# A change to a kernel

A Trainium2 kernel in Tile for eight cores. Each change is traced through the code before it is run; then its result is given, and at the end why.

## The reference

~~~python
import numpy as np
import jax
import jax.numpy as jnp
def _softmax(x, axis=-1):
    return jax.nn.softmax(x, axis=axis)
def _gelu(x):
    return jax.nn.gelu(x, approximate=True)
def _silu(x):
    return jax.nn.silu(x)
def _sigmoid(x):
    return jax.nn.sigmoid(x)
def _layernorm(x, axis=-1, eps=1e-05):
    m = jnp.mean(x, axis=axis, keepdims=True)
    v = jnp.var(x, axis=axis, keepdims=True)
    return (x - m) / jnp.sqrt(v + eps)
def _scatter_add(tgt, idx, src, axis=0):
    return tgt.at[idx].add(src)
def _segment_sum(src, seg, n):
    return jax.ops.segment_sum(src, seg, n)
kernel_name = 'mk_flamingo_gated_d1_seqx_r4_1cbab5'
def setup_float32(seed: int=0):
    np.random.seed(seed)
    _w = jnp.asarray
    def _rec_inputs():
        import jax
        import jax.numpy as jnp
        _rk = jax.random.key(0)
        x = -0.0002928 + 1 * jax.random.normal(jax.random.fold_in(_rk, 1), (2, 1024, 256), jnp.float32)
        _lenS = 1024 - jax.random.randint(jax.random.fold_in(_rk, 7), (2,), 0, max(1, 1024 // 4) + 1, jnp.int32)
        _lenS2 = 64 - jax.random.randint(jax.random.fold_in(_rk, 8), (2,), 0, max(1, 64 // 4) + 1, jnp.int32)
        _ctx_1024P = jax.random.normal(jax.random.fold_in(_rk, 11), (2, 16, 256), jnp.float32)
        _ctx_1024c = jax.random.dirichlet(jax.random.fold_in(_rk, 511), 0.3 * jnp.ones((16,), jnp.float32), (2, 64))
        _ctx_1024t = jnp.einsum('bsk,bkd->bsd', _ctx_1024c, _ctx_1024P)
        _ctx_1024t = _ctx_1024t * jax.lax.rsqrt(jnp.mean(jnp.square(_ctx_1024t)) + 1e-12) * 0.953939
        ctx_1024 = -1.39393e-06 + 0.999914 * (_ctx_1024t + 0.3 * jax.random.normal(jax.random.fold_in(_rk, 611), (2, 64, 256), jnp.float32))
        _g = jax.random.normal(jax.random.fold_in(_rk, 9001), (2, 1), jnp.float32)
        _g = jnp.sign(_g) * jnp.maximum(jnp.abs(_g), 1.0) + (_g == 0) * 1.0
        g_xattn = _g[0]
        g_ffn = _g[1]
        return (x, ctx_1024, g_xattn, g_ffn)
    x, ctx_1024, g_xattn, g_ffn = _rec_inputs()
    def _L0_xattn_setup():
        import jax, jax.numpy as jnp
        import numpy as np
        B, N, D_MODEL, H, DH = (2, 512, 256, 16, 64)
        SCALE = DH ** (-0.5)
        key = jax.random.key(0)
        ks = jax.random.split(key, 6)
        def lin(k, fan_in, shape):
            return jax.random.normal(k, shape, dtype=jnp.float32) / np.sqrt(fan_in)
        return {'x': jax.random.normal(ks[0], (B, N, D_MODEL), dtype=jnp.float32), 'context': jax.random.normal(ks[1], (B, N, D_MODEL), dtype=jnp.float32), 'Wq': lin(ks[2], D_MODEL, (D_MODEL, H * DH)), 'Wk': lin(ks[3], D_MODEL, (D_MODEL, H * DH)), 'Wv': lin(ks[4], D_MODEL, (D_MODEL, H * DH)), 'Wo': lin(ks[5], H * DH, (H * DH, D_MODEL)), 'bo': jnp.zeros((D_MODEL,), dtype=jnp.float32)}
    _L0_xattn_all = _L0_xattn_setup()
    _L0_xattn_in = {k: v for k, v in _L0_xattn_all.items() if k in ('Wq', 'Wk', 'Wv', 'Wo', 'bo')}
    del _L0_xattn_all
    def _L0_ffn_setup():
        import jax, jax.numpy as jnp
        import numpy as np
        B, T, H = (8, 512, 256)
        F = 1024
        E = 8
        TOP_K = 2
        key = jax.random.key(0)
        ks = jax.random.split(key, 6)
        s_h = 1.0 / np.sqrt(H)
        s_f = 1.0 / np.sqrt(F)
        return {'hidden_states': jax.random.normal(ks[0], (B, T, H), dtype=jnp.float32), 'gate_w': jax.random.uniform(ks[1], (H, E), minval=-s_h, maxval=s_h, dtype=jnp.float32), 'w1': jax.random.uniform(ks[2], (E, H, F), minval=-s_h, maxval=s_h, dtype=jnp.float32), 'b1': jax.random.uniform(ks[3], (E, F), minval=-s_h, maxval=s_h, dtype=jnp.float32), 'w2': jax.random.uniform(ks[4], (E, F, H), minval=-s_f, maxval=s_f, dtype=jnp.float32), 'b2': jax.random.uniform(ks[5], (E, H), minval=-s_f, maxval=s_f, dtype=jnp.float32)}
    _L0_ffn_all = _L0_ffn_setup()
    _L0_ffn_in = {k: v for k, v in _L0_ffn_all.items() if k in ('gate_w', 'w1', 'b1', 'w2', 'b2')}
    del _L0_ffn_all
    return {'x': x, 'ctx_1024': ctx_1024, 'g_xattn': g_xattn, 'g_ffn': g_ffn, 'L0_xattn_Wq': _L0_xattn_in['Wq'], 'L0_xattn_Wk': _L0_xattn_in['Wk'], 'L0_xattn_Wv': _L0_xattn_in['Wv'], 'L0_xattn_Wo': _L0_xattn_in['Wo'], 'L0_xattn_bo': _L0_xattn_in['bo'], 'L0_ffn_gate_w': _L0_ffn_in['gate_w'], 'L0_ffn_w1': _L0_ffn_in['w1'], 'L0_ffn_b1': _L0_ffn_in['b1'], 'L0_ffn_w2': _L0_ffn_in['w2'], 'L0_ffn_b2': _L0_ffn_in['b2']}
def reference_float32(x, ctx_1024, g_xattn, g_ffn, L0_xattn_Wq, L0_xattn_Wk, L0_xattn_Wv, L0_xattn_Wo, L0_xattn_bo, L0_ffn_gate_w, L0_ffn_w1, L0_ffn_b1, L0_ffn_w2, L0_ffn_b2):
    import jax
    import jax.numpy as jnp
    def _L0_xattn_ref(x, context, Wq, Wk, Wv, Wo, bo):
        import jax, jax.numpy as jnp
        import numpy as np
        B, N, D_MODEL, H, DH = (2, 512, 256, 16, 64)
        SCALE = DH ** (-0.5)
        b, n, _ = x.shape
        m = context.shape[1]
        q = (x @ Wq).reshape(b, n, H, DH)
        k = (context @ Wk * SCALE).reshape(b, m, H, DH)
        v = (context @ Wv).reshape(b, m, H, DH)
        scores = jnp.einsum('bihd,bjhd->bhij', q, k)
        attn = jax.nn.softmax(scores, axis=-1)
        out = jnp.einsum('bhij,bjhd->bihd', attn, v)
        out = out.reshape(b, n, H * DH)
        return out @ Wo + bo
    def _L0_ffn_ref(hidden_states, gate_w, w1, b1, w2, b2):
        import jax, jax.numpy as jnp
        import numpy as np
        B, T, H = (8, 512, 256)
        F = 1024
        E = 8
        TOP_K = 2
        b, t, h = hidden_states.shape
        seq_rep = hidden_states.mean(axis=1)
        router_logits = seq_rep @ gate_w
        probs = jax.nn.softmax(router_logits.astype(jnp.float32), axis=-1)
        top_w, top_i = jax.lax.top_k(probs, TOP_K)
        top_w = top_w / top_w.sum(axis=-1, keepdims=True)
        top_w = top_w.astype(hidden_states.dtype)
        combine = jnp.zeros((b, E), dtype=hidden_states.dtype)
        combine = combine.at[jnp.arange(b)[:, None], top_i].set(top_w)
        out = jnp.zeros_like(hidden_states)
        for e in range(E):
            hmid = jax.nn.gelu(jnp.einsum('bth,hf->btf', hidden_states, w1[e]) + b1[e], approximate=False)
            y = jnp.einsum('btf,fh->bth', hmid, w2[e]) + b2[e]
            out = out + combine[:, e][:, None, None] * y
        return out
    x = x + jnp.tanh(g_xattn[0]) * _L0_xattn_ref(_layernorm(x, axis=-1), ctx_1024, L0_xattn_Wq, L0_xattn_Wk, L0_xattn_Wv, L0_xattn_Wo, L0_xattn_bo)
    x = x + jnp.tanh(g_ffn[0]) * _L0_ffn_ref(_layernorm(x, axis=-1), L0_ffn_gate_w, L0_ffn_w1, L0_ffn_b1, L0_ffn_w2, L0_ffn_b2)
    return x
_drawn_inputs = setup_float32
def setup_float32(seed=0):
    import zlib
    import numpy as np
    out = dict(_drawn_inputs(seed))
    spreads = {'L0_xattn_bo': (0.0, 0.1)}
    factors = {'L0_ffn_b1': 7.112, 'L0_ffn_b2': 5.272}
    for name, (base, spread) in spreads.items():
        noise = np.random.default_rng([zlib.crc32(name.encode()), seed]).standard_normal(out[name].shape)
        drawn = base * np.exp(spread * noise) if base else spread * noise
        out[name] = jnp.asarray(drawn.astype(out[name].dtype))
    for name, factor in factors.items():
        out[name] = (out[name] * factor).astype(out[name].dtype)
    return out
def setup_inputs():
    return {k: jnp.asarray(v).astype(jnp.bfloat16) for k, v in setup_float32(0).items()}
def reference(**inputs):
    out = reference_float32(**{k: v.astype(jnp.float32) for k, v in inputs.items()})
    return jax.tree.map(lambda v: v.astype(jnp.bfloat16), out)
~~~

## The kernel

This version passes the check below.

~~~python
from contextlib import ExitStack
from concourse import mybir
import concourse.bass as bass
from concourse.libnrt import CoreAddress, get_dma_mask_from_physical, logical_to_physical_core_id
from concourse.masks import make_identity
BF = mybir.dt.bfloat16
F32 = mybir.dt.float32
U32 = mybir.dt.uint32
AF = mybir.ActivationFunctionType
ALU = mybir.AluOpType
AX = mybir.AxisListType
WF = 640
def input_shard_spec():
    return {"x": ("core_a", ("core_b", "hbm"), None), "ctx_1024": ("core_a", None, None)}
def nth_engine(mask, n):
    return [1 << i for i in range(16) if mask >> i & 1][n]
def kernel(tc, ins, outs):
    nc = tc.nc
    V, S, P, T = nc.vector, nc.scalar, nc.gpsimd, nc.tensor
    with (
        tc.sbuf_pool(name="sb", bufs=1) as sb,
        tc.psum_pool(name="ps", bufs=5) as ps,
        tc.psum_pool(name="po", bufs=1) as po,
        nc.allow_low_precision(reason="bf16 probabilities and residual"),
        tc.manual_schedule(),
        ExitStack() as stack,
    ):
        n_ps = [0]
        def bank(dt=F32):
            n_ps[0] += 1
            return ps.tile([128, 512 if dt == F32 else 1024], dt, tag="bank", name=f"bank{n_ps[0]}")
        def tile(shape, dt, name):
            return sb.tile(shape, dt, name=name)
        xt = tile([128, 2, 256], BF, "xt")
        ctx = tile([64, 256], BF, "ctx")
        wq = tile([128, 2, 1024], BF, "wq")
        wk = tile([128, 2, 1024], BF, "wk")
        wv = tile([128, 2, 1024], BF, "wv")
        wo = tile([128, 8, 256], BF, "wo")
        qsrc = ins["L0_xattn_Wq"].rearrange("(c p) f -> p c f", p=128)
        S.preload_act_table_set("natural_log_exp_and_others")
        nc.sync.dma_start(out=xt[:], in_=ins["x"].rearrange("o (t p) d -> p (o t) d", p=128))
        gx = tile([128, 2], BF, "gx")
        ksrc = ins["L0_xattn_Wk"].rearrange("(c p) f -> p c f", p=128)
        nc.sync.dma_start(out=wk[:, :, 0:512], in_=ksrc[:, :, 0:512])
        nc.sync.dma_start(out=ctx[:], in_=ins["ctx_1024"].rearrange("o k d -> (o k) d"))
        nc.sync.dma_start(out=wk[:, :, 512:1024], in_=ksrc[:, :, 512:1024])
        nc.sync.dma_start(out=wq[:, :, 0:512], in_=qsrc[:, :, 0:512])
        nc.sync.dma_start(out=wq[:, :, 512:1024], in_=qsrc[:, :, 512:1024])
        nc.sync.dma_start(out=gx[:, 0:1], in_=ins["g_xattn"][:].unsqueeze(0).broadcast_to([128, 1]))
        bo = tile([1, 256], BF, "bo")
        nc.sync.dma_start(out=bo[:], in_=ins["L0_xattn_bo"][:].unsqueeze(0))
        nc.sync.dma_start(out=wv[:], in_=ins["L0_xattn_Wv"].rearrange("(c p) f -> p c f", p=128))
        nc.sync.dma_start(out=wo[:], in_=ins["L0_xattn_Wo"].rearrange("(c p) f -> p c f", p=128))
        nc.sync.dma_start(out=gx[:, 1:2], in_=ins["g_ffn"][:].unsqueeze(0).broadcast_to([128, 1]))
        cw1 = tile([128, 2], F32, "cw1")
        gate = tile([128, 2, 8], BF, "gate")
        nc.sync.dma_start(out=gate[:], in_=ins["L0_ffn_gate_w"].rearrange("(c p) e -> p c e", p=128))
        b1r = tile([64, 128], BF, "b1r")
        nc.sync.dma_start(out=b1r[:], in_=ins["L0_ffn_b1"].rearrange("e (j p) -> (e j) p", p=128))
        w1p = tile([128, 8, 2, WF], BF, "w1p")
        for e in range(8):
            nc.sync.dma_start(
                out=w1p[:, e], in_=ins["L0_ffn_w1"][e].rearrange("(c p) f -> p c f", p=128)[:, :, 0:WF]
            )
        warm = tile([128, 512], BF, "warm")
        V.memset(warm[:], 0.0)
        ones = tile([128, 128], BF, "ones")
        V.memset(ones[:], 1.0)
        onesf = tile([128, 128], F32, "onesf")
        V.memset(onesf[:], 1.0)
        eps = tile([128, 1], F32, "eps")
        V.memset(eps[:], 1e-5)
        ind2 = tile([128, 2], BF, "ind2")
        V.memset(ind2[:], 0.0)
        V.memset(ind2[0:64, 0:1], 1.0)
        V.memset(ind2[64:128, 1:2], 1.0)
        onesq = tile([128, 128], BF, "onesq")
        V.memset(onesq[:], 1.0 / 256.0)
        mone = tile([128, 2], F32, "mone")
        V.memset(mone[:], -1.0)
        ident = tile([128, 128], BF, "ident")
        make_identity(nc, ident[:])
        pieces = [(0, slice(0, 256)), (1, slice(0, 160)), (1, slice(160, 256))]
        yall = [tile([128, 7, 256], BF, f"yall{t}") for t in range(2)]
        for piece in yall:
            P.memset(piece[:], 0.0)
        lall = tile([1, 4, 8], F32, "lall")
        cc = stack.enter_context(
            tc.collective(
                replica_groups=[list(range(8))], shared_outs=[lall[:, 0:3, :], *(piece[:] for piece in yall)], sems=1 + len(pieces)
            )
        )
        recv = cc.sems
        def dummies(n, cols=512):
            w = bank()
            for _ in range(n):
                T.matmul(w[:, 0:cols], lhsT=warm[:, 0:128], rhs=warm[:, 0:cols], start=True, stop=True)
        dummies(5)
        st1 = tile([128, 2, 6], F32, "st1")
        mv1 = tile([128, 2, 2], F32, "mv1")
        ln1 = tile([128, 2], F32, "ln1")
        rs1 = tile([128, 2], F32, "rs1")
        xn = tile([128, 2, 256], BF, "xn")
        xnT = tile([128, 2, 256], BF, "xnT")
        g2 = tile([128, 2], F32, "g2")
        tg = tile([128, 2], F32, "tg")
        tgbo = tile([128, 256], BF, "tgbo")
        P.memset(tgbo[:], 0.0)
        P.memset(cw1[:], 0.0)
        def tanh_gate(i):
            c = slice(i, i + 1)
            P.tensor_scalar(g2[:, c], gx[:, c], 2.0, 80.0, op0=ALU.mult, op1=ALU.min)
            S.activation(out=g2[:, c], in_=g2[:, c], func=AF.Exp)
            P.tensor_scalar(g2[:, c], g2[:, c], 1.0, None, op0=ALU.add)
            P.tensor_tensor(tg[:, c], g2[:, c], mone[:, c], op=ALU.pow)
            P.tensor_scalar(tg[:, c], tg[:, c], -2.0, 1.0, op0=ALU.mult, op1=ALU.add)
        ctxT = tile([128, 2, 64], BF, "ctxT")
        outp = [(0, slice(0, 256)), (1, slice(0, 128)), (1, slice(128, 256))]
        obank = [po.tile([128, 512], F32, tag=f"obank{n}", name=f"obank{n}") for n in range(3)]
        ob = [obank[n][:, 0 : cols.stop - cols.start] for n, (_, cols) in enumerate(outp)]
        def residual(ns=range(3)):
            for n in ns:
                t, cols = outp[n]
                T.matmul(ob[n], lhsT=ident[:], rhs=xt[:, t, cols], start=True, stop=False, skip_group_check=True)
        residual(range(2))
        dummies(1, 256)
        cp = bank(BF)
        for c in range(2):
            T.transpose(cp[:, c * 64 : (c + 1) * 64], ctx[:, c * 128 : (c + 1) * 128], ident[0:64, 0:64])
        for t in range(2):
            V.bn_stats(out=st1[:, t, :], in_=xt[:, t, :])
            V.bn_aggr(out=mv1[:, t, :], in_=st1[:, t, :])
            S.activation(out=ln1[:, t : t + 1], in_=mv1[:, t, 1:2], func=AF.Ln, bias=eps[:])
            if t == 1:
                S.copy(ctxT[:].rearrange("p c k -> p (c k)"), cp[:, 0:128])
            S.activation(out=rs1[:, t : t + 1], in_=ln1[:, t : t + 1], func=AF.Exp, scale=-0.5)
        dummies(1)
        for t in range(2):
            V.tensor_scalar(
                xn[:, t, :], xt[:, t, :], mv1[:, t, 0:1], rs1[:, t : t + 1], op0=ALU.subtract, op1=ALU.mult
            )
        def xn_transposed(t):
            tp = bank(BF)
            for c in range(2):
                T.transpose(tp[:, c * 128 : (c + 1) * 128], xn[:, t, c * 128 : (c + 1) * 128], ident[:])
            V.tensor_copy(xnT[:, :, t * 128 : (t + 1) * 128], tp[:, 0:256].rearrange("p (c k) -> p c k", c=2))
        def ctx_proj(w, between=lambda: None):
            b = [bank(), bank()]
            for j in range(8):
                if j == 4:
                    between()
                for c in range(2):
                    T.matmul(
                        b[j // 4][:, j % 4 * 64 : (j % 4 + 1) * 64],
                        lhsT=w[:, c, j * 128 : (j + 1) * 128],
                        rhs=ctxT[:, c, :],
                        start=(c == 0),
                        stop=(c == 1),
                    )
            return [x[:, 0:256] for x in b]
        def flat(ap):
            return ap.rearrange("p j k -> p (j k)")
        kT = tile([128, 8, 64], BF, "kT")
        vT = tile([128, 8, 64], BF, "vT")
        xn_transposed(0)
        kb = ctx_proj(wk, lambda: xn_transposed(1))
        S.mul(flat(kT[:, 0:4, :]), kb[0], 0.125)
        V.tensor_scalar(flat(kT[:, 4:8, :]), kb[1], 0.125, None, op0=ALU.mult)
        tanh_gate(0)
        P.tensor_scalar(tgbo[0:1, :], bo[:], tg[0:1, 0:1], None, op0=ALU.mult)
        qT = tile([128, 8, 256], BF, "qT")
        def q_tokens(g, b, toks):
            for jj in range(2):
                j = 2 * g + jj
                for c in range(2):
                    T.matmul(
                        b[:, jj * 256 + toks.start : jj * 256 + toks.stop],
                        lhsT=wq[:, c, j * 128 : (j + 1) * 128],
                        rhs=xnT[:, c, toks],
                        start=(c == 0),
                        stop=(c == 1),
                        skip_group_check=True,
                    )
        def q_copy(g, b, copy):
            copy(qT[:, 2 * g : 2 * g + 2, :].rearrange("p j k -> p (j k)"), b[:])
        def tok(t):
            return slice(t * 128, (t + 1) * 128)
        def half(h):
            return slice(h * 64, (h + 1) * 64)
        nmx = tile([128, 2, 2, 4, 2], BF, "nmx")
        rcx = tile([128, 2, 2, 2, 2, 2], BF, "rcx")
        et = tile([128, 2, 2, 2, 256], BF, "et")
        pT = tile([128, 2, 2, 2, 256], BF, "pT")
        vwo = tile([128, 2, 2, 2, 256], BF, "vwo")
        sT = {}
        kd = tile([128, 8, 2, 64], BF, "kd")
        def diagonal_keys():
            V.memset(kd[:], 0.0)
            for s in range(2):
                for par in range(2):
                    def of(x):
                        return x[half(par)].rearrange("p (u s i) k -> p u s i k", u=2, s=2)[:, :, s]
                    V.tensor_copy(of(kd[:, :, par ^ s, :]), of(kT))
        def row_max(u, b):
            for t in range(2):
                for jj in range(4):
                    T.matmul(
                        b[t][:, jj * 128 : (jj + 1) * 128],
                        lhsT=qT[:, 4 * u + jj, tok(t)],
                        rhs=kd[:, 4 * u + jj].rearrange("p h k -> p (h k)"),
                        start=True,
                        stop=True,
                    )
                V.tensor_reduce(
                    out=nmx[:, u, t].rearrange("p j h -> p (j h)"),
                    in_=b[t][:].rearrange("p (h k) -> p h k", h=8),
                    axis=AX.X,
                    op=ALU.max,
                    negate=True,
                )
        def all_scores_T(u, b):
            sT[u] = b
            for s in range(2):
                for i in range(2):
                    j = 4 * u + 2 * s + i
                    T.matmul(
                        b[s][:, i * 256 : (i + 1) * 256],
                        lhsT=kd[:, j].rearrange("p h k -> p (h k)"),
                        rhs=qT[:, j, :],
                        start=(i == 0),
                        stop=True,
                        skip_group_check=True,
                    )
        def scores_T(u, b):
            sT[u] = b
            for i in range(2):
                for s in range(2):
                    j = 4 * u + 2 * s + i
                    for par in range(2):
                        T.matmul(
                            b[s][half(par ^ s), i * 256 : (i + 1) * 256],
                            lhsT=kT[half(par), j, :],
                            rhs=qT[half(par), j, :],
                            start=(i == 0),
                            stop=True,
                            skip_group_check=True,
                        )
        wide = tile([128, 2, 2, 2, 2, 64], BF, "wide")
        def widen(columns):
            for s in range(2):
                for pos in range(2):
                    V.tensor_copy(
                        wide[:, s, :, :, pos, :], columns(s, pos).unsqueeze(3).broadcast_to([128, 2, 2, 64])
                    )
        def subtract_max(u):
            b = sT[u]
            widen(lambda s, pos: nmx[:, u, :, 2 * s : 2 * s + 2, pos].rearrange("p t i -> p i t"))
            for s in range(2):
                for i in range(2):
                    for t in range(2):
                        T.matmul(
                            b[s][:, i * 256 + t * 128 : i * 256 + t * 128 + 128],
                            lhsT=wide[:, s, i, t].rearrange("p h k -> p (h k)"),
                            rhs=ident[:],
                            start=False,
                            stop=True,
                            skip_group_check=True,
                        )
        def exps(u):
            b = sT[u]
            for s in range(2):
                S.activation(out=et[:, u, s].rearrange("p i k -> p (i k)"), in_=b[s][:], func=AF.Exp)
        def sums(u, b):
            for s in range(2):
                for t in range(2):
                    for i in range(2):
                        n = (s * 2 + t) * 2 + i
                        T.matmul(
                            b[:, 2 * n : 2 * n + 2], lhsT=et[:, u, s, i, tok(t)], rhs=ind2[:], start=True, stop=True
                        )
            return b
        def reciprocals(u, b):
            V.reciprocal(rcx[:, u].rearrange("p s t i h -> p (s t i h)"), b[:, 0:16])
        def spread(u, b):
            for s in range(2):
                for i in range(2):
                    for t in range(2):
                        n = (s * 2 + i) * 2 + t
                        for h in range(2):
                            for pos in range(2):
                                T.transpose(
                                    b[h][half(pos), n * 64 : (n + 1) * 64],
                                    rcx[half(h), u, s, t, i, pos : pos + 1].broadcast_to([64, 64]),
                                    ident[half(h), half(h)],
                                )
        def all_probs(u, b):
            widen(lambda s, pos: rcx[:, u, s, :, :, pos].rearrange("p t i -> p i t"))
            for s in range(2):
                for i in range(2):
                    for t in range(2):
                        n = (s * 2 + i) * 2 + t
                        T.transpose(
                            b[:, n * 128 : (n + 1) * 128], wide[:, s, i, t].rearrange("p h k -> p (h k)"), ident[:]
                        )
            V.tensor_tensor(
                pT[:, u].rearrange("p s i k -> p (s i k)"), et[:, u].rearrange("p s i k -> p (s i k)"), b[:], op=ALU.mult
            )
        def probs(u, h, b):
            def of(x):
                return x[:, u].rearrange("p s i (t h k) -> p (s i t) h k", t=2, h=2)[:, :, h, :]
            V.tensor_tensor(of(pT), of(et), b[h][:, 0:512].rearrange("p (n k) -> p n k", k=64), op=ALU.mult)
        def vwo_half(u, copies):
            b = [bank(), bank()]
            for i in range(2):
                for s in range(2):
                    j = 4 * u + 2 * s + i
                    for par in range(2):
                        T.matmul(
                            b[s][half(par ^ s), i * 256 : (i + 1) * 256],
                            lhsT=vT[half(par), j, :],
                            rhs=wo[half(par), j, :],
                            start=True,
                            stop=True,
                        )
            for s in range(2):
                if copies[s] is not None:
                    copies[s](vwo[:, u, s].rearrange("p i k -> p (i k)"), b[s][:])
        tc.mark_branch_hint_location("redo", 0)
        qb = [bank() for _ in range(2)]
        for t in range(2):
            for g in range(2):
                q_tokens(g, qb[g], tok(t))
                if t == 1:
                    q_copy(g, qb[g], (V.tensor_copy, S.copy)[g])
        for g in range(2, 4):
            b = bank()
            q_tokens(g, b, slice(0, 256))
            q_copy(g, b, (S.copy, V.tensor_copy)[g - 2])
        scores_T(0, [bank(), bank()])
        exps(0)
        vb = ctx_proj(wv)
        for i in range(2):
            V.tensor_scalar(flat(vT[:, 4 * i : 4 * i + 4, :]), vb[i], tg[:, 0:1], None, op0=ALU.mult)
        scores_T(1, [bank(), bank()])
        exps(1)
        def out_bias(ns=range(3)):
            for n in ns:
                t, cols = outp[n]
                T.matmul(ob[n], lhsT=ones[:], rhs=tgbo[:, cols], start=False, stop=False, skip_group_check=True)
        def attn_out(n, u):
            t, cols = outp[n]
            for s in range(2):
                for i in range(2):
                    T.matmul(
                        ob[n],
                        lhsT=pT[:, u, s, i, tok(t)],
                        rhs=vwo[:, u, s, i, cols],
                        start=False,
                        stop=(u == 1 and s == 1 and i == 1),
                        skip_group_check=True,
                    )
        reciprocals(0, sums(0, obank[2][:, 0:16]))
        out_bias(range(2))
        vwo_half(0, (S.copy, S.copy))
        sp0 = [bank(BF), bank(BF)]
        spread(0, sp0)
        s1 = sums(1, obank[2][:, 32:48])
        probs(0, 0, sp0)
        reciprocals(1, s1)
        probs(0, 1, sp0)
        clamped = tile([128, 32], BF, "clamped")
        unsafe = tile([128, 32], BF, "unsafe")
        every = rcx[:].rearrange("p u s t i h -> p (u s t i h)")
        V.tensor_scalar(clamped[:], every, 1e-30, 1e30, op0=ALU.max, op1=ALU.min)
        V.tensor_tensor(unsafe[:], clamped[:], every, op=ALU.not_equal)
        vwo_half(1, (S.copy, S.copy))
        sp1 = [bank(BF), bank(BF)]
        spread(1, sp1)
        count = bank()
        attn_out(0, 0)
        flag = tile([1, 1], U32, "flag")
        some = tile([1, 1], F32, "some")
        T.matmul(count[:, 0:32], lhsT=onesq[:], rhs=unsafe[:], start=True, stop=True)
        probs(1, 0, sp1)
        probs(1, 1, sp1)
        V.tensor_reduce(out=some[:], in_=count[0:1, 0:32], axis=AX.X, op=ALU.max)
        V.tensor_scalar(flag[:], some[:], 0.0, None, op0=ALU.is_gt)
        tanh_gate(1)
        attn_out(1, 0)
        residual(range(2, 3))
        out_bias(range(2, 3))
        attn_out(2, 0)
        for c in range(2):
            T.matmul(count[:, 32:40], lhsT=onesq[:], rhs=gate[:, c, :], start=(c == 0), stop=(c == 1))
        gatec = tile([128, 2, 8], BF, "gatec")
        V.tensor_tensor(gatec[:], gate[:], count[:, 32:40].unsqueeze(1).broadcast_to([128, 2, 8]), op=ALU.subtract)
        attn_out(0, 1)
        spare = [bank() for _ in range(4)] + [bank(BF)]
        redo = nc.values_load(
            flag[:],
            min_val=0,
            max_val=1,
            skip_runtime_bounds_check_because="a comparison gives 0 or 1",
        )
        with tc.If(redo != 0, label="redo"):
            diagonal_keys()
            for u in range(2):
                row_max(u, spare[0:2])
                all_scores_T(u, spare[2:4])
                subtract_max(u)
                exps(u)
                reciprocals(u, sums(u, spare[0]))
                all_probs(u, spare[4])
            residual()
            out_bias()
            for n in range(3):
                attn_out(n, 0)
            attn_out(0, 1)
        attn_out(1, 1)
        attn_out(2, 1)
        x2 = tile([128, 2, 256], BF, "x2")
        st2 = tile([128, 3, 6], F32, "st2")
        mv2 = tile([128, 2, 2], F32, "mv2")
        ln2 = tile([128, 2], F32, "ln2")
        rs2 = tile([128, 2], F32, "rs2")
        fill = []
        def fillers(a, b, n=512):
            w = bank()
            fill[:] = [w]
            for e in range(a, b):
                T.matmul(w[:, 0:n], lhsT=w1p[:, e, 0, 0:128], rhs=warm[:, 0:n], start=True, stop=True)
        x2n = tile([128, 2, 256], BF, "x2n")
        x2nT = tile([128, 2, 256], BF, "x2nT")
        def transposed(src, t, dst, copy):
            tp = bank(BF)
            for c in range(2):
                T.transpose(tp[:, c * 128 : (c + 1) * 128], src[:, t, c * 128 : (c + 1) * 128], ident[:])
            copy(dst[:, :, tok(t)], tp[:, 0:256].rearrange("p (c k) -> p c k", c=2))
        def ln2_apply(t):
            V.tensor_scalar(
                x2n[:, t, :], x2[:, t, :], mv2[:, t, 0:1], rs2[:, t : t + 1], op0=ALU.subtract, op1=ALU.mult
            )
        x2T = tile([128, 2, 256], BF, "x2T")
        z = tile([128, 2, 8], F32, "z")
        zb = bank()
        def logits(t):
            for c in range(2):
                T.matmul(
                    zb[:, t * 8 : t * 8 + 8], lhsT=x2T[:, c, tok(t)], rhs=gatec[:, c, :], start=(c == 0), stop=(c == 1)
                )
        S.copy(x2[:, 0, :], ob[0])
        V.bn_stats(out=st2[:, 0, :], in_=ob[0])
        S.copy(x2[:, 1, 0:128], ob[1])
        S.copy(x2[:, 1, 128:256], ob[2])
        V.bn_stats(out=st2[:, 1, :], in_=ob[1])
        V.bn_aggr(out=mv2[:, 0, :], in_=st2[:, 0, :])
        V.bn_stats(out=st2[:, 2, :], in_=ob[2])
        tps = [bank(BF) for _ in range(3)]
        for t in range(2):
            for c in range(2):
                T.transpose(tps[t + t * c][:, c * 128 : (c + 1) * 128], x2[:, t, c * 128 : (c + 1) * 128], ident[:])
        S.copy(x2T[:, 0, tok(1)], tps[1][:, 0:128])
        S.copy(x2T[:, :, tok(0)], tps[0][:, 0:256].rearrange("p (c k) -> p c k", c=2))
        V.tensor_copy(x2T[:, 1, tok(1)], tps[2][:, 128:256])
        V.bn_aggr(out=mv2[:, 1, :], in_=st2[:, 1:3, :])
        S.activation(out=ln2[:], in_=mv2[:, :, 1], func=AF.Ln, bias=eps[:])
        S.activation(out=rs2[:], in_=ln2[:], func=AF.Exp, scale=-0.5)
        logits(0)
        fillers(0, 1)
        logits(1)
        fillers(1, 2)
        V.tensor_scalar(z[:].rearrange("p t e -> p (t e)"), zb[:, 0:16], 1.0 / 1024.0, None, op0=ALU.mult)
        S.preload_act_table(AF.Gelu)
        lg = bank()
        for t in range(2):
            T.matmul(lg[0:1, 0:8], lhsT=rs2[:, t : t + 1], rhs=z[:, t, :], start=(t == 0), stop=(t == 1))
        fillers(2, 4)
        V.tensor_copy(lall[:, 3, :], lg[0:1, 0:8])
        b2b = tile([128, 8, 256], BF, "b2b")
        V.memset(b2b[0:1, 0, 0:1], 0.0)
        nc.sync.dma_start(out=b2b[:], in_=ins["L0_ffn_b2"][:].unsqueeze(0).broadcast_to([128, 8, 256]))
        ln2_apply(0)
        tp1 = bank(BF)
        T.transpose(tp1[:, 0:64], b1r[:], ident[0:64, 0:64])
        b1T = tile([128, 64], F32, "b1T")
        S.copy(b1T[:], tp1[:, 0:64])
        for arm in tc.SwitchCoreId([mybir.EngineType.Pool], n=128):
            rank = arm.logical % 8
            sends = []
            for slot in range(3):
                peer = rank // 4 * 4 + (rank - 1 - slot) % 4
                phys = logical_to_physical_core_id(arm.logical - rank + peer, arm.node_id_4)
                mask = get_dma_mask_from_physical(arm.pa.phys, phys)
                sends.append(
                    bass.RemoteDMATransfer(
                        dma_engine_mask=nth_engine(mask, slot),
                        srcs=[lall[:, 3, :]],
                        dsts=[
                            bass.Dst(
                                lall[:, slot, :],
                                rid=arm.pa.rid,
                                pnc=CoreAddress.from_physical(phys).pnc,
                                write_sem=recv[0].sem,
                            )
                        ],
                        alu_op=bass.HOSTGEN_ALU_COPY,
                    )
                )
            cc.remote_dma_fused(sends)
        cc.wait_inc(recv[0], 3, acquire=[lall[:, 0:3, :]])
        ln2_apply(1)
        transposed(x2n, 0, x2nT, S.copy)
        transposed(x2n, 1, x2nT, S.copy)
        fillers(4, 7)
        fillers(7, 8, 64)
        logit = tile([1, 8], F32, "logit")
        V.tensor_reduce(out=logit[:], in_=lall[:].rearrange("p r e -> p e r"), axis=AX.X, op=ALU.add)
        top = tile([1, 8], F32, "top")
        V.max(top[:], logit[:])
        idx = tile([1, 8], U32, "idx")
        V.max_index(idx[:], top[:], logit[:])
        def load_idx(eng):
            return nc.values_load_multi_w_load_instructions(
                idx[0:1, 0:2],
                engines=(eng.engine,),
                min_val=0,
                max_val=7,
                skip_runtime_bounds_check_because="max_index over 8 values returns 0..7",
            )[1]
        w1r = tile([128, 2, 2, 1024 - WF], BF, "w1r")
        w2s = tile([128, 2, 8, 256], BF, "w2s")
        es = load_idx(nc.sync)
        def load_w2(k, c):
            nc.sync.dma_start(
                out=w2s[:, k, c],
                in_=ins["L0_ffn_w2"][bass.ds(es[k], 1)].rearrange("o (c p) f -> p (o c) f", p=128)[:, c],
            )
        def load_w1(k):
            nc.sync.dma_start(
                out=w1r[:, k],
                in_=ins["L0_ffn_w1"][bass.ds(es[k], 1)].rearrange("o (c p) f -> p (o c) f", p=128)[:, :, WF:1024],
            )
        for k in range(2):
            load_w1(k)
        load_w2(0, slice(0, 4))
        load_w2(0, slice(4, 8))
        load_w2(1, slice(0, 4))
        load_w2(1, slice(4, 8))
        b1s = tile([128, 2, 8], F32, "b1s")
        ev = load_idx(V)
        for k in range(2):
            V.tensor_copy(b1s[:, k, :], b1T[:, bass.ds(ev[k] * 8, 8)])
        eg = load_idx(P)
        d = tile([1, 1], F32, "d")
        V.tensor_sub(d[:], top[:, 0:1], top[:, 1:2])
        hT = tile([128, 2, 8, 256], BF, "hT")
        ep = load_idx(T)
        cw = tile([128, 2], F32, "cw")
        fused = ((1, (2, 3)), (0, (4, 5)), (0, (6, 7)), (1, (6, 7)))
        def ffn1(k, js):
            fuse = (k, js) in fused
            whole = bank()
            b = [whole[:, 0:256], whole[:, 256:512] if fuse or js[0] != 0 else bank()[:, 0:256]]
            for jj, j in enumerate(js):
                for c in range(2):
                    if j * 128 < WF:
                        w = w1p[:, bass.ds(ep[k], 1), c, j * 128 : (j + 1) * 128].rearrange("p o f -> p (o f)")
                    else:
                        w = w1r[:, k, c, j * 128 - WF : (j + 1) * 128 - WF]
                    T.matmul(b[jj], lhsT=w, rhs=x2nT[:, c, :], start=(c == 0), stop=(c == 1))
            if not fuse:
                for jj, j in enumerate(js):
                    S.activation(
                        out=hT[:, k, j, :], in_=b[jj], func=AF.Gelu, bias=b1s[:, k, j : j + 1]
                    )
            else:
                pre = tile([128, 2, 256], F32, f"pre{k}{js[0]}")
                V.tensor_tensor(
                    pre[:],
                    whole[:].rearrange("p (j k) -> p j k", j=2),
                    b1s[:, k, js[0] : js[0] + 2].unsqueeze(2).broadcast_to([128, 2, 256]),
                    op=ALU.add,
                )
                S.activation(out=hT[:, k, js[0] : js[0] + 2, :], in_=pre[:], func=AF.Gelu)
        th = tile([1, 1], F32, "th")
        for k in range(2):
            for js in ((0, 1), (2, 3)):
                ffn1(k, js)
                if (k, js) == (0, (0, 1)):
                    S.activation(out=th[:], in_=d[:], func=AF.Tanh, scale=0.5)
                if (k, js) == (0, (2, 3)):
                    V.tensor_scalar(cw1[0:1, 0:1], th[:], 0.5, 0.5, op0=ALU.mult, op1=ALU.add)
                    V.tensor_scalar(cw1[0:1, 1:2], th[:], -0.5, 0.5, op0=ALU.mult, op1=ALU.add)
        cb = bank()
        T.matmul(cb[:, 0:2], lhsT=onesf[:], rhs=cw1[:], start=True, stop=True)
        V.tensor_scalar(cw[:], cb[:, 0:2], tg[:, 1:2], None, op0=ALU.mult)
        acc = tile([128, 2, 256], F32, "acc")
        y = [tile([128, 256], BF, f"y{t}") for t in range(2)]
        first = [obank[t][:, 0:256] for t in range(2)]
        b2t = tile([128, 256], BF, "b2t")
        x2b = tile([128, 2, 256], F32, "x2b")
        def weighted_b2():
            def row(k):
                return b2b[:, bass.ds(eg[k], 1), :].rearrange("p o f -> p (o f)")
            P.tensor_scalar(b2t[:], row(1), cw[:, 1:2], None, op0=ALU.mult)
            for t in range(2):
                P.tensor_tensor(x2b[:, t, :], x2[:, t, :], b2t[:], op=ALU.add)
        def add_b2(t):
            row = b2b[:, bass.ds(ev[0], 1), :].rearrange("p o f -> p (o f)")
            V.scalar_tensor_tensor(x2b[:, t, :], row, cw[:, 0:1], x2b[:, t, :], op0=ALU.mult, op1=ALU.add)
        def ffn2_first(t, js):
            for j in js:
                T.matmul(
                    first[t],
                    lhsT=hT[:, 0, j, tok(t)],
                    rhs=w2s[:, 0, j, :],
                    start=(j == 0),
                    stop=(j == 7),
                    skip_group_check=True,
                )
        second = {}
        def ffn2_second(i, js=range(8)):
            t, cols = pieces[i]
            if 0 in js:
                second[i] = bank()[:, 0 : cols.stop - cols.start]
            b = second[i]
            for j in js:
                T.matmul(b, lhsT=hT[:, 1, j, tok(t)], rhs=w2s[:, 1, j, cols], start=(j == 0), stop=(j == 7), skip_group_check=True)
            if 7 in js:
                V.scalar_tensor_tensor(y[t][:, cols], b, cw[:, 1:2], acc[:, t, cols], op0=ALU.mult, op1=ALU.add)
        weighted_b2()
        ffn1(1, (4,))
        ffn1(0, (4, 5))
        ffn1(0, (6, 7))
        ffn1(1, (5,))
        ffn1(1, (6, 7))
        def accumulate(t):
            V.scalar_tensor_tensor(acc[:, t, :], first[t], cw[:, 0:1], x2b[:, t, :], op0=ALU.mult, op1=ALU.add)
        add_b2(0)
        add_b2(1)
        ffn2_first(0, range(6))
        ffn2_first(1, range(1))
        ffn2_first(0, range(6, 8))
        accumulate(0)
        ffn2_second(0, range(4))
        ffn2_first(1, range(1, 2))
        ffn2_second(0, range(4, 8))
        ffn2_first(1, range(2, 8))
        accumulate(1)
        ffn2_second(1)
        ffn2_second(2)
        for arm in tc.SwitchCoreId([mybir.EngineType.Pool], n=128):
            rank = arm.logical % 8
            root = logical_to_physical_core_id(arm.logical - rank, arm.node_id_4)
            if rank:
                to = CoreAddress.from_physical(root)
                for i, (t, cols) in enumerate(pieces):
                    cc.remote_dma(
                        yall[t][:, rank - 1, cols],
                        y[t][:, cols],
                        remote_sem=recv[1 + i],
                        pid=to.pnc,
                        routing_id=arm.pa.rid,
                        dma_engine_mask=get_dma_mask_from_physical(arm.pa.phys, root),
                    )
            else:
                peers = [logical_to_physical_core_id(arm.logical + r, arm.node_id_4) for r in range(1, 8)]
                n_inc = sum(get_dma_mask_from_physical(p, arm.pa.phys).bit_count() for p in peers)
                for i, (t, cols) in enumerate(pieces):
                    cc.wait_inc(recv[1 + i], n_inc, acquire=[yall[t][:, :, cols]])
        odst = outs[0].rearrange("b (r t p) d -> p (b r) t d", p=128, t=2)
        for t in range(2):
            S.dma_start(out=odst[:, 0, t, :], in_=y[t][:])
        for t in range(2):
            nc.sync.dma_start(out=odst[:, 1:8, t, :], in_=yall[t][:])
~~~

## The check

Each version is built for the chip and then run in the instruction-level simulator with its race detector on. The run must end, and the outputs must be finite and agree with the reference within bounds. A version can fail by a data race, a semaphore race, a deadlock, NaN or inf, wrong values, a read of memory that it has not written, or a refusal by the build. The simulator fills memory that was never written with NaN and refuses most reads of bytes that still belong to an earlier tile. Tile gives a tile its slot at its first write; tiles of one tag take their slots in the order in which the code first writes them, while other ready work may be reordered; a deadlock over slots is found when the kernel is built.

## Change 1, to the kernel above

~~~diff
--- before.py
+++ after.py
@@ -35,6 +35,7 @@
         ctx = tile([64, 256], BF, "ctx")
         wq = tile([128, 2, 1024], BF, "wq")
         wk = tile([128, 2, 1024], BF, "wk")
+        b2p = tile([128, 8, 256], BF, "b2p")
         wv = tile([128, 2, 1024], BF, "wv")
         wo = tile([128, 8, 256], BF, "wo")
         qsrc = ins["L0_xattn_Wq"].rearrange("(c p) f -> p c f", p=128)
@@ -50,10 +51,13 @@
         nc.sync.dma_start(out=gx[:, 0:1], in_=ins["g_xattn"][:].unsqueeze(0).broadcast_to([128, 1]))
         bo = tile([1, 256], BF, "bo")
         nc.sync.dma_start(out=bo[:], in_=ins["L0_xattn_bo"][:].unsqueeze(0))
+        V.memset(b2p[:], 0.0)
+        nc.sync.dma_start(out=b2p[0:1], in_=ins["L0_ffn_b2"][:].unsqueeze(0))
         nc.sync.dma_start(out=wv[:], in_=ins["L0_xattn_Wv"].rearrange("(c p) f -> p c f", p=128))
         nc.sync.dma_start(out=wo[:], in_=ins["L0_xattn_Wo"].rearrange("(c p) f -> p c f", p=128))
-        nc.sync.dma_start(out=gx[:, 1:2], in_=ins["g_ffn"][:].unsqueeze(0).broadcast_to([128, 1]))
-        cw1 = tile([128, 2], F32, "cw1")
+        nc.sync.dma_start(out=gx[0:1, 1:2], in_=ins["g_ffn"][:].unsqueeze(0))
+        cw1 = tile([1, 2], F32, "cw1")
+        cwb = tile([128, 4], BF, "cwb")
         gate = tile([128, 2, 8], BF, "gate")
         nc.sync.dma_start(out=gate[:], in_=ins["L0_ffn_gate_w"].rearrange("(c p) e -> p c e", p=128))
         b1r = tile([64, 128], BF, "b1r")
@@ -67,8 +71,6 @@
         V.memset(warm[:], 0.0)
         ones = tile([128, 128], BF, "ones")
         V.memset(ones[:], 1.0)
-        onesf = tile([128, 128], F32, "onesf")
-        V.memset(onesf[:], 1.0)
         eps = tile([128, 1], F32, "eps")
         V.memset(eps[:], 1e-5)
         ind2 = tile([128, 2], BF, "ind2")
@@ -107,14 +109,20 @@
         tg = tile([128, 2], F32, "tg")
         tgbo = tile([128, 256], BF, "tgbo")
         P.memset(tgbo[:], 0.0)
-        P.memset(cw1[:], 0.0)
+        P.memset(cwb[:], 0.0)
+        hg = tile([1, 2], F32, "hg")
         def tanh_gate(i):
+            p = slice(0, 1) if i else slice(0, 128)
             c = slice(i, i + 1)
-            P.tensor_scalar(g2[:, c], gx[:, c], 2.0, 80.0, op0=ALU.mult, op1=ALU.min)
-            S.activation(out=g2[:, c], in_=g2[:, c], func=AF.Exp)
-            P.tensor_scalar(g2[:, c], g2[:, c], 1.0, None, op0=ALU.add)
-            P.tensor_tensor(tg[:, c], g2[:, c], mone[:, c], op=ALU.pow)
-            P.tensor_scalar(tg[:, c], tg[:, c], -2.0, 1.0, op0=ALU.mult, op1=ALU.add)
+            P.tensor_scalar(g2[p, c], gx[p, c], 2.0, 80.0, op0=ALU.mult, op1=ALU.min)
+            S.activation(out=g2[p, c], in_=g2[p, c], func=AF.Exp)
+            P.tensor_scalar(g2[p, c], g2[p, c], 1.0, None, op0=ALU.add)
+            P.tensor_tensor(tg[p, c], g2[p, c], mone[p, c], op=ALU.pow)
+            if i:
+                P.tensor_scalar(hg[:, 0:1], tg[p, c], -1.0, 0.5, op0=ALU.mult, op1=ALU.add)
+                P.tensor_scalar(hg[:, 1:2], tg[p, c], -0.5, None, op0=ALU.add)
+            else:
+                P.tensor_scalar(tg[p, c], tg[p, c], -2.0, 1.0, op0=ALU.mult, op1=ALU.add)
         ctxT = tile([128, 2, 64], BF, "ctxT")
         outp = [(0, slice(0, 256)), (1, slice(0, 128)), (1, slice(128, 256))]
         obank = [po.tile([128, 512], F32, tag=f"obank{n}", name=f"obank{n}") for n in range(3)]
@@ -462,12 +470,12 @@
                 T.transpose(tps[t + t * c][:, c * 128 : (c + 1) * 128], x2[:, t, c * 128 : (c + 1) * 128], ident[:])
         S.copy(x2T[:, 0, tok(1)], tps[1][:, 0:128])
         S.copy(x2T[:, :, tok(0)], tps[0][:, 0:256].rearrange("p (c k) -> p c k", c=2))
+        V.bn_aggr(out=mv2[:, 1, :], in_=st2[:, 1:3, :])
         V.tensor_copy(x2T[:, 1, tok(1)], tps[2][:, 128:256])
-        V.bn_aggr(out=mv2[:, 1, :], in_=st2[:, 1:3, :])
         S.activation(out=ln2[:], in_=mv2[:, :, 1], func=AF.Ln, bias=eps[:])
         S.activation(out=rs2[:], in_=ln2[:], func=AF.Exp, scale=-0.5)
+        fillers(0, 1)
         logits(0)
-        fillers(0, 1)
         logits(1)
         fillers(1, 2)
         V.tensor_scalar(z[:].rearrange("p t e -> p (t e)"), zb[:, 0:16], 1.0 / 1024.0, None, op0=ALU.mult)
@@ -475,11 +483,20 @@
         lg = bank()
         for t in range(2):
             T.matmul(lg[0:1, 0:8], lhsT=rs2[:, t : t + 1], rhs=z[:, t, :], start=(t == 0), stop=(t == 1))
-        fillers(2, 4)
+        b2b = tile([128, 8, 256], BF, "b2b")
+        bb = [obank[n][:] for n in range(3)] + [bank()[:]]
+        def broadcast_b2(n):
+            T.matmul(
+                bb[n], lhsT=ones[:], rhs=b2p[:, 2 * n : 2 * n + 2, :].rearrange("p e f -> p (e f)"), start=True, stop=True
+            )
+        def copy_b2(n, copy):
+            copy(b2b[:, 2 * n : 2 * n + 2, :].rearrange("p e f -> p (e f)"), bb[n])
+        broadcast_b2(3)
+        broadcast_b2(0)
         V.tensor_copy(lall[:, 3, :], lg[0:1, 0:8])
-        b2b = tile([128, 8, 256], BF, "b2b")
-        V.memset(b2b[0:1, 0, 0:1], 0.0)
-        nc.sync.dma_start(out=b2b[:], in_=ins["L0_ffn_b2"][:].unsqueeze(0).broadcast_to([128, 8, 256]))
+        w2p = tile([128, 8, 256], BF, "w2p")
+        V.memset(w2p[0:1, 0, 0:1], 0.0)
+        nc.sync.dma_start(out=w2p[:], in_=ins["L0_ffn_w2"][:, 0:128, :].rearrange("e p f -> p e f"))
         ln2_apply(0)
         tp1 = bank(BF)
         T.transpose(tp1[:, 0:64], b1r[:], ident[0:64, 0:64])
@@ -512,7 +529,10 @@
         ln2_apply(1)
         transposed(x2n, 0, x2nT, S.copy)
         transposed(x2n, 1, x2nT, S.copy)
-        fillers(4, 7)
+        copy_b2(3, S.copy)
+        broadcast_b2(1)
+        broadcast_b2(2)
+        fillers(4, 5)
         fillers(7, 8, 64)
         logit = tile([1, 8], F32, "logit")
         V.tensor_reduce(out=logit[:], in_=lall[:].rearrange("p r e -> p e r"), axis=AX.X, op=ALU.add)
@@ -543,9 +563,9 @@
             )
         for k in range(2):
             load_w1(k)
-        load_w2(0, slice(0, 4))
+        load_w2(0, slice(1, 4))
         load_w2(0, slice(4, 8))
-        load_w2(1, slice(0, 4))
+        load_w2(1, slice(1, 4))
         load_w2(1, slice(4, 8))
         b1s = tile([128, 2, 8], F32, "b1s")
         ev = load_idx(V)
@@ -590,11 +610,16 @@
                 if (k, js) == (0, (0, 1)):
                     S.activation(out=th[:], in_=d[:], func=AF.Tanh, scale=0.5)
                 if (k, js) == (0, (2, 3)):
-                    V.tensor_scalar(cw1[0:1, 0:1], th[:], 0.5, 0.5, op0=ALU.mult, op1=ALU.add)
-                    V.tensor_scalar(cw1[0:1, 1:2], th[:], -0.5, 0.5, op0=ALU.mult, op1=ALU.add)
+                    copy_b2(0, V.tensor_copy)
+                    copy_b2(1, V.tensor_copy)
+                    V.tensor_scalar(cw1[:, 0:1], th[:], hg[:, 0:1], hg[:, 0:1], op0=ALU.mult, op1=ALU.add)
+                    V.tensor_scalar(cw1[:, 1:2], th[:], hg[:, 1:2], hg[:, 0:1], op0=ALU.mult, op1=ALU.add)
+                    V.tensor_copy(cwb[0:1, 0:2], cw1[:])
+                    V.tensor_tensor(cwb[0:1, 2:4], cw1[:], cwb[0:1, 0:2], op=ALU.subtract)
+                    copy_b2(2, V.tensor_copy)
         cb = bank()
-        T.matmul(cb[:, 0:2], lhsT=onesf[:], rhs=cw1[:], start=True, stop=True)
-        V.tensor_scalar(cw[:], cb[:, 0:2], tg[:, 1:2], None, op0=ALU.mult)
+        T.matmul(cb[:, 0:4], lhsT=ones[:], rhs=cwb[:], start=True, stop=True)
+        V.tensor_reduce(out=cw[:], in_=cb[:, 0:4].rearrange("p (h k) -> p k h", h=2), axis=AX.X, op=ALU.add)
         acc = tile([128, 2, 256], F32, "acc")
         y = [tile([128, 256], BF, f"y{t}") for t in range(2)]
         first = [obank[t][:, 0:256] for t in range(2)]
@@ -609,12 +634,16 @@
         def add_b2(t):
             row = b2b[:, bass.ds(ev[0], 1), :].rearrange("p o f -> p (o f)")
             V.scalar_tensor_tensor(x2b[:, t, :], row, cw[:, 0:1], x2b[:, t, :], op0=ALU.mult, op1=ALU.add)
+        def w2(k, j, cols):
+            if j == 0:
+                return w2p[:, bass.ds(ep[k], 1), cols].rearrange("p o f -> p (o f)")
+            return w2s[:, k, j, cols]
         def ffn2_first(t, js):
             for j in js:
                 T.matmul(
                     first[t],
                     lhsT=hT[:, 0, j, tok(t)],
-                    rhs=w2s[:, 0, j, :],
+                    rhs=w2(0, j, slice(0, 256)),
                     start=(j == 0),
                     stop=(j == 7),
                     skip_group_check=True,
@@ -626,7 +655,7 @@
                 second[i] = bank()[:, 0 : cols.stop - cols.start]
             b = second[i]
             for j in js:
-                T.matmul(b, lhsT=hT[:, 1, j, tok(t)], rhs=w2s[:, 1, j, cols], start=(j == 0), stop=(j == 7), skip_group_check=True)
+                T.matmul(b, lhsT=hT[:, 1, j, tok(t)], rhs=w2(1, j, cols), start=(j == 0), stop=(j == 7), skip_group_check=True)
             if 7 in js:
                 V.scalar_tensor_tensor(y[t][:, cols], b, cw[:, 1:2], acc[:, t, cols], op0=ALU.mult, op1=ALU.add)
         weighted_b2()
~~~

### Trace

1. The diff, hunk by hunk.
 - New tile `b2p` [128, 8, 256] bf16, 4 KiB per partition.
 - `b2p` is zeroed on Vector, then row 0 is loaded by a sync DMA. `gx` column 1 is loaded on partition 0 only. `cw1` shrinks to [1, 2], and `cwb` [128, 4] bf16 is new.
 - `onesf` is removed.
 - `P.memset(cwb)` replaces that of `cw1`. `hg` [1, 2] is new, and `tanh_gate(1)` works on partition 0 and writes `hg`.
 - `bn_aggr` and a `tensor_copy` swap places, and so do `fillers(0, 1)` and `logits(0)`.
 - `fillers(2, 4)` goes. `b2b` is now filled from PSUM through `obank[0..2]` and one "bank" tile. `w2p` [128, 8, 256] takes the DMA that `b2b` had.
 - `copy_b2(3)`, `broadcast_b2(1)` and `broadcast_b2(2)` are added, and `fillers(4, 7)` becomes `(4, 5)`.
 - `load_w2` takes chunks 1..3 in place of 0..3.
 - The `cw1` arithmetic, `cwb`, the matmul into `cb[:, 0:4]` and the reduce into `cw` change.
 - `w2(k, j, cols)` picks `w2p` for j = 0, in both ffn2 functions.

2. `b2p`. `V.memset(b2p[:], 0.0)` comes before `nc.sync.dma_start(out=b2p[0:1], ...)`. The two writes overlap on partition 0, and Tile orders a write after a write. The shapes agree: `L0_ffn_b2` is (8, 256), so the source is [1, 8, 256]. Every partition is written before the matmuls read 128 rows, so no NaN enters the product.

3. `gx` and the gate. `g_ffn` is `_g[1]` of a (2, 1) array, hence shape (1,), and `unsqueeze(0)` gives [1, 1], which matches `gx[0:1, 1:2]`. Does any reader still want column 1 on other partitions? `tanh_gate(0)` reads column 0. `tanh_gate(1)` reads `gx[0:1, 1:2]`. Its chain `g2`, `mone`, `tg` stays on partition 0. The other reader of `tg[:, 1:2]` was the old `cw` line, now removed; `vT` and `tgbo` use column 0. No unwritten byte is read.

4. Gate arithmetic. After the pow, `tg` holds r = 1/(e^{2g}+1), and tanh g = 1 − 2r. `hg[:, 0:1]` = 0.5 − r = tanh(g)/2, and `hg[:, 1:2]` = r − 0.5 = −tanh(g)/2. Then `cw1[:, 0:1]` = th·tanh/2 + tanh/2, and `cw1[:, 1:2]` = −th·tanh/2 + tanh/2. The old version computed (0.5 ± 0.5·th)·tanh; the same. The two pointer scalars are both fp32, so they have the same dtype, as the Trainium skill's VectorE page demands for scalars of one instruction, and all start at partition 0.

5. `cwb`. Pool zeroes [128, 4] early. Vector writes columns 0:2 with bf16(cw1) and columns 2:4 with cw1 minus that. The matmul with `ones` (K = 128, M = 128, N = 4) sums one nonzero row, so each partition gets hi0, hi1, lo0, lo1. `"p (h k) -> p k h"` with h = 2 puts column h·2 + k at [k, h], so the X reduction gives hi_k + lo_k. The output `cw` is [128, 2] fp32. About 16 mantissa bits survive. Does precision suffer? The final output is bf16, so this error lies well below it.

6. The `bn_aggr` swap. `st2[:, 1, :]` and `st2[:, 2, :]` are both written by `bn_stats` lines above it, and the `ln2` activation follows it. The order holds.

7. Slots of tag "bank", five. The first-write order here is now tps0, tps1, tps2 (by T), filler 0, zb, filler 1, lg, bb3, tp1, the two `transposed` banks, filler 4, filler 7. Filler 1 is the sixth and can need a `tps` slot; the three `x2T` copies that release them come earlier and wait on nothing later. lg and bb3 likewise follow freed tiles: fillers have no reader, and zb ends at the `z` line before the lg matmul. Can bb3 block? It lives until `copy_b2(3, S.copy)`, which stands after the `transposed` calls. While it lives, lg, tp1 and two transposes want slots, so five at most even with nothing released early. Filler 4 comes after `copy_b2(3)` in the text. Even if slots were taken in strict rotation, bb3's slot would be wanted by filler 7, five tiles later, again after the copy. No cycle.

8. Reuse of `obank`. `broadcast_b2(0)` writes `obank[0]`, columns 0:512, with start=True. Its previous readers are `S.copy(x2[:, 0, :], ob[0])` and `V.bn_stats(... ob[0])`, both earlier in the text, so Tile's write-after-read wait covers them. `obank[1]` and `obank[2]` are written later still, after their `x2` copies and `bn_stats`. The old `sums` in `obank[2]` were consumed by the reciprocals. All 512 columns are written before `copy_b2` reads 512. The output is exactly one 2 KiB bank, which the Trainium skill's PSUM page sets as the limit.

9. Then `first[t] = obank[t][:, 0:256]`. `copy_b2(0)` and `copy_b2(1)` are in the ffn1 loop on Vector at (k, js) = (0, (2, 3)), while `ffn2_first` starts with j = 0 after `weighted_b2()`. Its start=True therefore waits for the copies through the same tile. The earlier accumulation group ends in `attn_out(n, 1)`, earlier in the text, and the new groups begin with start=True.

10. `b2b` coverage. n = 3 fills experts 6:8, n = 0 fills 0:2, n = 1 fills 2:4, n = 2 fills 4:6. All four copies are issued before `weighted_b2` on Pool and `add_b2` on Vector. The copies read PSUM on Scalar and Vector, which may; Pool touches SBUF only. Could Vector wait in a circle at `copy_b2(2)`? Its matmul is on T before the first ffn1 matmul and depends only on old `obank` readers. That closes it.

11. `w2p`. The source `L0_ffn_w2[:, 0:128, :]` as `p e f` is [128, 8, 256], rows 0..127 of each expert. In `load_w2`, `"o (c p) f -> p (o c) f"` makes chunk c rows 128c..128c+127, so chunk 0 is what `w2p` holds. The one-element memset is overwritten by the following DMA, which Tile orders.

12. `w2s[:, k, 0]` is now never written. Readers: `w2(0, j, ...)` and `w2(1, j, cols)` return `w2p` at j = 0 and `w2s` for j = 1..7. Chunks 1:4 and 4:8 cover 1..7. No stale read.

13. The dynamic operand: `w2p[:, bass.ds(ep[k], 1), cols]` has ep in 0..7 on the T engine, loaded by `load_idx(T)`. At the extreme, expert 7 and columns 160:256, it ends at element 2048, inside the row. It is now a moving operand, where `w1p` uses the same register as a stationary one; both are SBUF reads with partitions from dim 0, and the Trainium skill does not say that they differ. A small risk remains.

14. Fewer fillers. They only wrote scratch banks. `ffn1` reads `w1p` by a runtime index, so it depends on all eight loads; dropping fillers for experts 2, 3, 5 and 6 removes no needed wait. No semaphore count of the collective is altered: three lall sends and the `pieces` sends are as before.

15. Weighing. No fault was found. The riskiest new access is `obank[0..1]`, used for the bias broadcast between the second attention sum and `ffn2_first`. It is closed by `copy_b2(0, V.tensor_copy)` and `copy_b2(1, V.tensor_copy)` coming before `ffn2_first` on the same tiles. The runtime-indexed moving operand comes next. The forecast is a pass.

Verdict before the run: it passes the check (chance of passing: 90 in 100).

### Result

The version passed the check.

## Why change 1 passed

A near version gave wrong values:

~~~text
AssertionError: relative error 5.635098e-02 > 2e-2
assert 0.056350975719893885 < 0.02
~~~

From that version to this one:

~~~diff
--- before.py
+++ after.py
@@ -52,4 +52,5 @@
         bo = tile([1, 256], BF, "bo")
         nc.sync.dma_start(out=bo[:], in_=ins["L0_xattn_bo"][:].unsqueeze(0))
+        V.memset(b2p[:], 0.0)
         nc.sync.dma_start(out=b2p[0:1], in_=ins["L0_ffn_b2"][:].unsqueeze(0))
         nc.sync.dma_start(out=wv[:], in_=ins["L0_xattn_Wv"].rearrange("(c p) f -> p c f", p=128))
@@ -79,5 +80,4 @@
         onesq = tile([128, 128], BF, "onesq")
         V.memset(onesq[:], 1.0 / 256.0)
-        V.memset(b2p[:], 0.0)
         mone = tile([128, 2], F32, "mone")
         V.memset(mone[:], -1.0)
~~~

The version passes; the near version shows one way to break it, the order of two writes to `b2p`. Here `V.memset(b2p[:], 0.0)` stands before `nc.sync.dma_start(out=b2p[0:1], in_=ins["L0_ffn_b2"][:].unsqueeze(0))`. Both write partition 0. Tile keeps overlapping writes in the order the code writes them, so the load lands last: row 0 holds `b2` and the other 127 rows hold zero. `broadcast_b2` contracts all 128 rows with `ones`, so each output partition receives exactly row 0, and `copy_b2` puts it in `b2b`.

The near version had the memset after the load, behind `V.memset(onesq[:], 1.0 / 256.0)`. Dependency tracking then ordered the zeroing after the load. No race arises and every byte is written, but all of `b2p` is zero, so `b2b` is zero and the expert output bias drops out of `weighted_b2` and `add_b2`. The message fits: a finite error, `relative error 5.635098e-02 > 2e-2`, from a missing term whose input is scaled by `'L0_ffn_b2': 5.272`. The only lines that differ are that memset's two places.

The rule comes from the code's order with Tile's tracking of write-after-write: it enforces the order written, not the one intended. The zero fill of the other rows is needed because the matmul reads them all.

The trace in hindsight. The forecast was right, and step 2 decided it: it quoted both `b2p` writes in order and saw that they overlap on partition 0. Of the values it said only that no NaN enters; the near run adds that the order also keeps the bias values.

One false detail, step 10: the matmul "depends only on old `obank` readers". `broadcast_b2(2)` also reads `ones` and `b2p`, so it waits for the Vector memsets and the sync load as well. Those stand far earlier in the code, so the absence of a circle holds.

The pass settles for the simulator the doubt of step 13 about the runtime-indexed moving operand `w2p`, and bears out step 7 in that the slots do not deadlock; neither was run on a chip. No step rested on left-out lines.

To carry over. When a change zero-fills a whole tile and loads one row of it by DMA, check that the fill is written before the load, since Tile will faithfully order a later fill over the loaded row and leave finite wrong values.
